# A change to a kernel

A Trainium2 kernel in raw Bass. Each change is traced through the code before it is run; then its result is given, and at the end why.

## The inputs

From the reference program:

~~~python
kernel_name = 'mk_xattn_seq_d1_seqx_r2_59d396'
~~~

The reference program's inputs, by name, type and shape:

~~~text
x: float32 [16, 100, 640]
ctx_768: float32 [16, 722, 384]
L0_xattn_Wq: float32 [640, 640]
L0_xattn_Wk: float32 [384, 640]
L0_xattn_Wv: float32 [384, 640]
L0_xattn_Wq_ca: float32 [4, 640]
L0_xattn_Wk_ca: float32 [384, 640]
L0_xattn_Wv_ca: float32 [384, 640]
L0_xattn_Wout: float32 [640, 640]
L0_xattn_b_out: float32 [640]
~~~

## The kernel

This version passes the check below. Parts that the changes do not touch are left out, as marked.

~~~python
from contextlib import ExitStack
import concourse.bass as bass
from concourse import mybir
F32 = mybir.dt.float32
F32R = mybir.dt.float32r
ALU = mybir.AluOpType
ACT = mybir.ActivationFunctionType
AX = mybir.AxisListType
B, S, H = 16, 100, 640
HEADS = 8
D = H // HEADS
C = 384
T = 4
KEYS = 722 - T
NT = B * S
R = HEADS * S
HT = HEADS * T
ST = 3 * HT
SCALE = float(D) ** -0.5
CT = C // 128
FT = H // 128
KT = 6
KP = (KEYS + KT - 1) // KT
KPAD = KT * KP
HALF = KPAD // 2
RH = R // 2
GT = 4 * S
STK = 3 * D // 2
EX = STK - D
SLOTS = 4
def pieces(f):
    found = []
    for h in range(HEADS):
        lo, hi = max(128 * f, D * h), min(128 * (f + 1), D * (h + 1))
        if lo < hi:
            found.append((h, lo - D * h, lo - 128 * f, hi - lo))
# ... lines 37 to 52 left out
def build(nc, x, xT, encT, encN, caT, asel, Wq, WqT, Wk, Wv, WqcaBD, Wkca, Wvca, Wout, bout, out):
    q_d = nc.dram_tensor("q_split", [2, H, NT], F32R).ap()
    g_d = nc.dram_tensor("g_split", [2, HT, NT], F32R).ap()
    v2_d = nc.dram_tensor("v2_split", [2, B, T, H], F32R).ap()
    m_d = nc.dram_tensor("m_split", [FT, 128, B, 2, HT], F32R).ap()
    hs_d = nc.dram_tensor("hs_all", [H, NT], F32).ap()
    program(nc, x, xT, encT, encN, caT, asel, Wq, WqT, Wk, Wv, WqcaBD, Wkca, Wvca, Wout, bout, out,
            q_d, g_d, v2_d, m_d, hs_d)
def program(nc, x, xT, encT, encN, caT, asel, Wq, WqT, Wk, Wv, WqcaBD, Wkca, Wvca, Wout, bout, out,
            q_d, g_d, v2_d, m_d, hs_d):
    with ExitStack() as ctx:
        def sb(name, shape, dt=F32):
            return ctx.enter_context(nc.sbuf_tensor(name, shape, dt))
        def pair(name, shape):
            return [sb(f"{name}_{p}", shape, F32R) for p in "hl"]
        def sem(name):
            return ctx.enter_context(nc.semaphore(name))
# ... lines 70 to 75 left out
        ident, headmask = sb("ident", [128, 128]), sb("headmask", [ST, HEADS])
        Wv_s = pair("Wv", [128, CT, H])
        wk_keep = sb("Wk_keep", [128, 2 * CT * H], F32R)
        eT_keep = sb("encT_keep", [128, 2 * CT * KEYS], F32R)
        Wk_s = [wk_keep[:, p * CT * H:(p + 1) * CT * H].rearrange("p (c n) -> p c n", c=CT) for p in range(2)]
        Wo_s = [t[:, 0:FT * H].rearrange("p (c n) -> p c n", c=FT) for t in (wk_keep, eT_keep)]
        eT = [eT_keep[:, p * CT * KEYS:(p + 1) * CT * KEYS].rearrange("p (c k) -> p c k", c=CT) for p in range(2)]
        encT_raw, enc_raw = sb("encT_raw", [128, CT * KEYS]), sb("enc_raw", [128, KT * C])
        rawT = encT_raw[:, :].rearrange("p (c k) -> p c k", c=CT)
        rawN = enc_raw[0:KP, :].rearrange("p (k c) -> p k c", k=KT)
        eN_keep = [sb(f"encN_{p}", [128, KT * C], F32R) for p in "hl"]
        eN = [t[0:KP, :].rearrange("p (k c) -> p k c", k=KT) for t in eN_keep]
        kT_keep = sb("kT", [128, 4 * KEYS], F32R)
        kT = [[kT_keep[:, (2 * j + p) * KEYS:(2 * j + p + 1) * KEYS] for p in range(2)] for j in range(2)]
        kst_keep = sb("kstack", [128, 2 * SLOTS * KEYS], F32R)
        kst = kst_keep[0:STK, :].rearrange("p (a j k) -> p a j k", a=2, j=SLOTS)
        P_keep = sb("probs", [128, PRING * KPAD])
        P = [P_keep[:, j * KPAD:(j + 1) * KPAD] for j in range(PRING)]
        PT_keep = pair("PT", [128, KT, R])
        PT = [t[0:KP, :, :] for t in PT_keep]
        UT_keep = sb("UT", [128, CT * 8 * S], F32R)
        UT = UT_keep[:, 0:CT * 8 * S].rearrange("p (c h a n) -> p c h a n", c=CT, h=4, a=2)
        qst = pair("qstack", [STK, HEADS, S])
        hs = sb("hs", [D, RH])
        negmax, total, inv = sb("negmax", [S, HEADS]), sb("total", [S, HEADS]), sb("inv", [S, HEADS])
        xs = [t[:, :].rearrange("p (c n) -> p c n", c=FT) for t in pair("xTb", [128, FT * S])]
        ar, As = sb("a_raw", [ST, S]), sb("a", [ST, S], F32R)
        g = sb("g_in", [ST, S], F32R)
        gbd = sb("gbd", [ST, HEADS, S], F32R)
        v2_keep = sb("v2bd", [128, H], F32R)
        v2 = v2_keep[0:ST, :]
        Mbd = sb("Mbd", [128, FT, 3, 2 * HT], F32R)
        fmask = sb("fmask", [128, FT, 3])
        XM_keep = sb("XM", [128, HEADS * 2 * HT], F32R)
        XM = XM_keep[0:S, :].rearrange("p (h n) -> p h n", h=HEADS)
        P1_keep = sb("P1", [128, HEADS * S])
# ... lines 112 to 119 stand in the diff
        st1 = sb("st1", [S, 3, HEADS])
        st2 = sb("st2", [S, 3, HEADS])
        def wq_tile(p, c, j0, n):
            if c < CT:
                return Wv_s[p][:, c, j0 * 128:(j0 + n) * 128]
            if p == 1 and c == FT - 1 and j0 >= 3:
                return v2_keep[:, (j0 - 3) * 128 + 2 * FT * HT:(j0 - 3 + n) * 128 + 2 * FT * HT]
            at = (2 * (c - CT) + p) * H
            return UT_keep[:, at + j0 * 128:at + (j0 + n) * 128]
        def wq_cuts(p, c):
            return ((0, 3), (3, 2)) if p == 1 and c == FT - 1 else ((0, 5),)
        wg = [v2_keep[:, p * FT * HT:(p + 1) * FT * HT].rearrange("p (c n) -> p c n", c=FT) for p in range(2)]
        ca_s = [XM_keep[:, p * CT * B * T:(p + 1) * CT * B * T].rearrange("p (c n) -> p c n", c=CT) for p in range(2)]
        wkca = [kst_keep[:, p * CT * H:(p + 1) * CT * H].rearrange("p (c n) -> p c n", c=CT) for p in range(2)]
        wvca = Wk_s
# ... lines 135 to 141 stand in the diff
        MST = 2 * B * HT
        mst = [kT_keep[:, j * MST:(j + 1) * MST] for j in range(2)]
        xT_s = [[[PT_keep[p][:, c, HALFCOLS] if g % 2 == 0 else eN_keep[p][:, c * GT:(c + 1) * GT]
                  for c in range(FT)] for p in range(2)] for g in range(GROUPS)]
        first_head = [f * 128 // D for f in range(FT)]
        wq_raw = [P_keep[:, c * H:(c + 1) * H] if c < CT else encT_raw[:, (c - CT) * H:(c - CT + 1) * H]
                  for c in range(FT)]
        wg_raw = encT_raw[:, 2 * H:2 * H + FT * HT].rearrange("p (c n) -> p c n", c=FT)
        ca_raw = encT_raw[:, 3 * H:3 * H + CT * B * T].rearrange("p (c n) -> p c n", c=CT)
        wkca_raw = wk_raw = P_keep[:, 0:CT * H].rearrange("p (c n) -> p c n", c=CT)
        wvca_raw = wv_raw = encT_raw[:, 0:CT * H].rearrange("p (c n) -> p c n", c=CT)
        x_raw = [enc_raw[:, c * GT:(c + 1) * GT] for c in range(FT)]
        SLOT3 = (0, 1, 2, 3, 5, 4)
        def q_out(g, j, p):
            rows = slice(0, 128 if j < FT else HT)
            return PT_keep[p][rows, j, 0:GT] if g < 3 else PT_keep[p][rows, SLOT3[j], HALFCOLS]
        psS = [ctx.enter_context(nc.psum_tensor(f"psS{j}", [128, 2, 512], F32)) for j in range(2)]
        psT = ctx.enter_context(nc.psum_tensor("psT", [128, 2, 512], F32))
        psB = ctx.enter_context(nc.psum_tensor("psB", [128, 2, 512], F32))
        def ps_q(g, j):
            six = (psS[0][:, 0], psS[0][:, 1], psS[1][:, 0], psS[1][:, 1], psT[:, 0], psT[:, 1])
            three = (psT[:, 1], psB[:, 1], psT[:, 0])
            bank = six[j] if g == 0 else (three[j % 3] if g < 3 else psB[:, 1])
            return bank[0:(128 if j < FT else HT), 0:GT]
# ... lines 166 to 172 left out
        products_done = "scores pt u kp hsp b2s b2t xm b2c b2t2 cmm"
        exps_and_highs = "exp pthi uhi khi hscopy b2exp p1hi xmcopy xmhi b2exp2 p2hi encThi encNhi wohi chi"
        steps_and_lows = """negmax inv norm ptlo ulo klo hs b2max b2sub b2sum b2inv b2norm p1lo xmadd xmlo
            c2copy c2add c2max c2sub c2sum c2inv c2norm p2lo clo csum cres ready"""
# ... lines 177 to 203 left out
        def slot(t, k, n=1):
            return t[:, k * H:(k + n) * H]
        HW = H // 2
# ... lines 207 to 216 left out
        def hs_parts():
            return psT[0:D, :, 0:4 * S].rearrange("d b (h a n) -> d b h a n", h=2, a=2)
        def heads4(ap):
            return ap.rearrange("p (h n) -> p h n", h=4)
        def halves(ap):
            return ap.rearrange("p (a k) -> p a k", a=2)
        with nc.Block() as block:
            @block.sync
            def _(sp):
# ... lines 226 to 228 left out
                def load_q(b, first=False):
                    free("scores", HEADS * b, first)
                    for p in range(2):
                        q3 = q_d[p].rearrange("(h d) n -> d h n", d=D)[:, :, bass.ds(b * S, S)]
                        sp.dma_start(raw(qst[p][0:D, :, :]), raw(q3)).then_inc(s["qin"], 16)
                        qh = q_d[0].rearrange("(h d) n -> d h n", d=D)[p * EX:(p + 1) * EX, :, bass.ds(b * S, S)]
                        sp.dma_start(raw(qst[p][D:STK, :, :]), raw(qh)).then_inc(s["qin"], 16)
# ... lines 236 to 239 left out
                def load_ga(b, first=False):
                    free("gbd", b, first)
                    for k, p in enumerate((0, 1, 0)):
                        sp.dma_start(raw(g[k * HT:(k + 1) * HT, :]), raw(g_d[p][:, bass.ds(b * S, S)]))\
# ... lines 244 to 259 left out
                def lift(b, f, heads=range(HEADS), first=False):
                    wait_apart(sp, s["klo"], FT * b + f + 1, s["passed_sp"])
                    for h, r0, a0, n in pieces(f):
# ... lines 263 to 267 left out
                        high = kT[f % 2][0][a0:a0 + n, :].rearrange("p (o k) -> p o k", o=1)
                        sp.dma_start(raw(kst[r0:r0 + n, :, j, :]), raw(high.to_broadcast([n, 2, KEYS])))\
                          .then_inc(s_lift[f, h], 16)
                        for p, r, m in low_pieces(r0, n):
                            sp.dma_start(raw(kst[D + r - EX * p:D + r - EX * p + m, p, j, :]),
                                         raw(kT[f % 2][1][a0 + r - r0:a0 + r - r0 + m, :])).then_inc(s_lift[f, h], 16)
                def load_v2(b):
                    for k, p in enumerate((0, 0, 1)):
                        src = v2_d[p][bass.ds(b, 1)].to_broadcast([HEADS, T, H])
                        sp.dma_start(raw(v2[k * HT:(k + 1) * HT, :]), raw(src)).then_inc(s["v2in"], 16)
                def store_hs(b, half):
                    wait_apart(sp, s["hs"], 2 * b + half + 2, s["passed_sp"])
                    dst = hs_d.rearrange("(a h d) n -> a d h n", a=2, d=D)[half][:, :, bass.ds(b * S, S)]
# ... lines 281 to 283 left out
                def load_heads(h, n):
                    sp.dma_start(hraw[:, 0:n, :], WqT[h * D:(h + n) * D, :].rearrange("(h d) n -> d h n", d=D))\
# ... lines 286 to 430 left out
                sp.dma_start(bias, bout.rearrange("(o n) -> o n", o=1).to_broadcast([128, H])).then_inc(s["bias"], 16)
# ... lines 432 to 454 left out
            def _(pool):
                def spread_g(b, first=False):
# ... lines 457 to 467 left out
                    low = slice(2 * HT, ST)
                    nc.gpsimd.tensor_tensor(As[low, :], ar[low, :], As[low, :], ALU.subtract).then_inc(s["a"], 1)
                    pool.wait_ge(s["a"], b + 1)
                def split_x(b, first=False):
# ... lines 472 to 476 left out
                    nc.gpsimd.tensor_tensor(xs[1], xr, xs[0], ALU.subtract).then_inc(s["xlo"], 1)
# ... lines 478 to 486 left out
                def encT_low(b):
                    for c in range(PARTS):
                        pool.wait_ge(s["encThi"], PARTS * (b - 1) + c + 1)
                        nc.gpsimd.tensor_tensor(eT[1][:, c, :], rawT[:, c, :], eT[0][:, c, :],
                                                ALU.subtract).then_inc(s["encT"], 1)
                        pool.wait_ge(s["encT"], PARTS * (b - 1) + c + 1)
                def enc_low(b):
                    for c in range(PARTS):
                        ks = slice(c * KQ, (c + 1) * KQ)
                        pool.wait_ge(s["encNhi"], PARTS * b + c + 1)
                        nc.gpsimd.tensor_tensor(eN[1][:, ks, :], rawN[:, ks, :], eN[0][:, ks, :],
                                                ALU.subtract).then_inc(s["encN"], 1)
# ... lines 499 to 512 left out
                def enc0_low():
                    for c in range(CT):
                        pool.wait_ge(s["enc0hi"], c + 1)
                        nc.gpsimd.tensor_tensor(eT[1][:, c, :], rawT[:, c, :], eT[0][:, c, :],
                                                ALU.subtract).then_inc(s["enc0lo"], 1)
                        pool.wait_ge(s["enc0lo"], c + 1)
                def wv_low():
                    for c in range(CT):
                        pool.wait_ge(s["wvhi"], c + 1)
                        nc.gpsimd.tensor_tensor(Wv_s[1][:, c, :], wv_raw[:, c, :], Wv_s[0][:, c, :],
                                                ALU.subtract).then_inc(s["wvlo"], 1)
                        pool.wait_ge(s["wvlo"], c + 1)
                nc.gpsimd.memset(ident[:, :], 0.0).then_inc(s["const"], 1)
                nc.gpsimd.memset(headmask[:, :], 1.0).then_inc(s["const"], 1)
                pool.wait_ge(s["const"], 2)
                nc.gpsimd.affine_select(out=ident[:, :], in_=ident[:, :], compare_op=ALU.not_equal, fill=1.0,
                                        base=0, pattern=[[-1, 128]], channel_multiplier=1).then_inc(s["const"], 1)
                done = 3
                for k in range(3):
                    block = headmask[k * HT:(k + 1) * HT, :]
# ... lines 533 to 541 left out
                for c in range(FT):
                    for op in (dict(base=128 * c - D * first_head[c], pattern=[[-D, 3]], channel_multiplier=1),
                               dict(base=D - 1 - 128 * c + D * first_head[c], pattern=[[D, 3]], channel_multiplier=-1)):
# ... lines 545 to 570 left out
                def wo_low(c):
                    pool.wait_ge(s["wohi"], c + 1)
                    nc.gpsimd.tensor_tensor(Wo_s[1][:, c, :], wo_raw(c), Wo_s[0][:, c, :],
                                            ALU.subtract).then_inc(s["wolo"], 1)
# ... lines 575 to 582 left out
            def _(pe):
                def scores(i, h):
# ... lines 585 to 595 left out
                    for half in range(2):
                        k0 = half * (KEYS - HALF)
                        for p in range(2):
                            mm = pe.matmul(psS[score_slot[h]][0:S, half, 0:HALF], qst[p][:, h, :],
                                           kst[:, p, h % SLOTS, k0:k0 + HALF], start=(p == 0), stop=(p == 1))
                    mm.then_inc(s["scores"], 1)
                def keys(b, f, first=False):
# ... lines 603 to 616 left out
                    for half in range(2):
                        k0 = half * (KEYS - HALF)
                        j = 0
                        for c in range(CT):
                            for w, e in products(Wk_s, eT):
                                mm = pe.matmul(keys_in(f, first)[:, half, 0:HALF], w[:, c, f * 128:(f + 1) * 128],
                                               e[:, c, k0:k0 + HALF], start=(j == 0), stop=(j == 3 * CT - 1))
                                j += 1
                    mm.then_inc(s["kp"], 1)
                def turn(i, h, first=False):
# ... lines 627 to 633 left out
                    for k in range(KT):
                        mm = pe.transpose(psT[0:KP, k // 3, (k % 3) * S:(k % 3 + 1) * S],
                                          P[h % PRING][0:S, k * KP:(k + 1) * KP], ident[0:S, 0:S])
                    mm.then_inc(s["pt"], 1)
                def context(i, u, first=False):
# ... lines 639 to 649 left out
                    for k in range(KT):
                        for e, a in products(eN, PT):
                            mm = pe.matmul(psB[:, 1, 0:RH], e[:, k, c * 128:(c + 1) * 128],
                                           a[:, k, half * RH:(half + 1) * RH], start=(j == 0), stop=(j == 3 * KT - 1))
                            j += 1
                    mm.then_inc(s["u"], 1)
                def values(i, half, last=False):
# ... lines 657 to 665 left out
                    for h in range(4):
                        hh = slice((4 * half + h) * D, (4 * half + h + 1) * D)
                        both = psT[0:D, h // 2, (h % 2) * 2 * S:(h % 2 + 1) * 2 * S]
                        o = psT[0:D, h // 2, (h % 2) * 2 * S:(h % 2) * 2 * S + S]
                        def high(c):
                            return pe.matmul(both, Wv_s[0][:, c, hh], UT[:, c, h, :, :].rearrange("p a n -> p (a n)"),
                                             start=(c == 0), stop=(c == CT - 1))
                        for c in range(CT - 1):
                            high(c)
                        for c in range(CT):
                            pe.matmul(o, Wv_s[1][:, c, hh], UT[:, c, h, 0, :], start=False, stop=False)
                        pe.matmul(o, v2[:, hh], P2T[:, :], start=False, stop=False)
                        mm = high(CT - 1)
                    mm.then_inc(s["hsp"], 1)
                def b2_scores(i, half, first=False):
                    if half == 0:
# ... lines 682 to 688 stand in the diff
                              gbd[:, 4 * half:4 * half + 4, :].rearrange("p h j -> p (h j)"),
                              start=True, stop=True).then_inc(s["b2s"], 1)
                def b2_turn(i, half):
                    if half == 0:
                        pe.wait_ge(s["b2norm"], i + 1)
                        if isinstance(i, int) and i == 0:
                            pe.wait_ge(s["const"], 20)
                    else:
                        pe.wait_ge(s["p1lo"], 2 * i + 1)
                    for h in range(4):
                        mm = pe.transpose(psB[0:S, 0, h * S:(h + 1) * S], P1[:, 4 * half + h, :], ident[0:S, 0:S])
                    mm.then_inc(s["b2t"], 1)
                def b2_xm(i):
                    pe.wait_ge(s["p1lo"], 2 * i + 2)
                    pe.wait_ge(s["xlo"], i + 1)
                    pe.wait_ge(s["mbd"], 3 * i + 3)
                    o = psB[0:S, 0, :].rearrange("p (h n) -> p h n", h=HEADS)
                    for c, n in ((0, 3), (2, 3), (4, 2), (1, 3), (3, 3)):
                        hh = slice(first_head[c], first_head[c] + n)
                        pe.matmul(o[:, hh, :], xs[0][:, c, :], Mbd[:, c, 0:n, :], start=(c == 0), stop=False)
                    for c, n in ((0, 2), (1, 3), (2, 2), (3, 3), (4, 2)):
                        hh = slice(first_head[c], first_head[c] + n)
                        mm = pe.matmul(o[:, hh, 0:HT], xs[1][:, c, :], Mbd[:, c, 0:n, 0:HT], start=False,
                                       stop=(c == FT - 1))
# ... lines 713 to 729 stand in the diff
                    if first:
                        pe.wait_ge(s["wolo"], FT)
                        pe.wait_ge(s["exp"], HEADS * B)
                    else:
                        pe.wait_ge(s["csum"], 2 * r + j - 1)
                    for half in range(2):
                        k = 0
                        for c in range(FT):
                            for a, w in products(hsT[j], Wo_s):
                                mm = pe.matmul(psS[j][0:n, half, 0:HW], a[:, c, 0:n], w[:, c, half * HW:(half + 1) * HW],
                                               start=(k == 0), stop=(k == 3 * FT - 1))
                                k += 1
                    mm.then_inc(s["cmm"], 1)
                def query(g, j):
# ... lines 744 to 752 left out
                    for c in range(FT):
# ... lines 754 to 756 left out
                        for a, b in products(w, xT_s[g]):
                            mm = pe.matmul(ps_q(g, j), a, b[c], start=(n == 0), stop=(n == 3 * FT - 1))
                            n += 1
                    mm.then_inc(s["q"], 1)
                def first_queries():
                    for c in range(FT):
                        pe.wait_ge(s["wqlo"], c + 1 + (c == FT - 1))
                        pe.wait_ge(s["xTlo"], c + 1)
                        for j in range(FT):
                            w = [wq_tile(p, c, j, 1) for p in range(2)]
                            for n, (a, b) in enumerate(products(w, xT_s[0])):
                                mm = pe.matmul(ps_q(0, j), a, b[c], start=(c == 0 and n == 0),
                                               stop=(c == FT - 1 and n == 2))
                            if c == FT - 1:
                                mm.then_inc(s["q"], 1)
                    pe.wait_ge(s["wlo"], 1)
                    n = 0
                    for c in range(FT):
                        for a, b in products(wg, xT_s[0]):
                            mm = pe.matmul(ps_q(0, FT), a[:, c, :], b[c], start=(n == 0), stop=(n == 3 * FT - 1))
                            n += 1
                    mm.then_inc(s["q"], 1)
                def ca_keys():
                    pe.wait_ge(s["wlo"], 3)
                    for h in range(HEADS):
                        n = 0
                        for c in range(CT):
                            for w, a in products(wkca, ca_s):
                                mm = pe.matmul(psB[0:D, 0, h * B * T:(h + 1) * B * T], w[:, c, h * D:(h + 1) * D],
                                               a[:, c, :], start=(n == 0), stop=(n == 3 * CT - 1))
                                n += 1
                    mm.then_inc(s["k2"], 1)
                def ca_values():
                    pe.wait_ge(s["wlo"], 4)
                    for j in range(2):
# ... lines 792 to 794 left out
                        for c in range(CT):
                            for a, w in products(ca_s, wvca):
                                mm = pe.matmul(psB[0:B * T, 1 - j, 0:320], a[:, c, :], w[:, c, j * 320:(j + 1) * 320],
                                               start=(n == 0), stop=(n == 3 * CT - 1))
                                n += 1
                        mm.then_inc(s["v2"], 1)
                def m_head(h):
# ... lines 802 to 805 left out
                    for c in range(FT):
                        for n, (w, k) in enumerate(products(wqT[h % WRING], k2T)):
                            mm = pe.matmul(ps_m(c)[:, h * B * T:(h + 1) * B * T], w[:, c * 128:(c + 1) * 128],
                                           k[:, h, :], start=(n == 0), stop=(n == 2))
                    mm.then_inc(s["m"], 1)
                def batch(i, first=False, last=False):
# ... lines 812 to 845 left out
                    b2_xm(i)
                    scores(i, 6)
                    if not first:
                        values(i - 1, 1)
                    if not last:
                        keys(i + 1, 0)
                    turn(i, 4, first)
                    scores(i, 7)
                    context(i, 0, first)
                    turn(i, 5)
                    b2_scores2(i)
                    if last:
# ... lines 858 to 871 stand in the diff
                        scores(i + 1, 1)
                first_queries()
                ca_keys()
                ca_values()
# ... lines 876 to 919 left out
            def _(act):
# ... lines 921 to 929 left out
                def pt_high(i, h, first=False):
# ... lines 931 to 936 left out
                    nc.scalar.activation(
                        PT[0][:, :, h * S:(h + 1) * S].rearrange("p (a k) n -> p a k n", a=2),
                        psT[0:KP, :, 0:3 * S].rearrange("p a (k n) -> p a k n", k=3), ACT.Copy).then_inc(s["pthi"], 1)
                def k_high(b, f, first=False):
# ... lines 941 to 948 left out
                    nc.scalar.activation(halves(kT[f % 2][0][:, :]), without_overlap(keys_in(f, first), 128),
                                         ACT.Copy).then_inc(s["khi"], 1)
                def encT_high(b, c):
                    act.wait_ge(s[f"rawT{c}"], 16 * b)
                    nc.scalar.activation(eT[0][:, c, :], rawT[:, c, :], ACT.Copy).then_inc(s["encThi"], 1)
                def enc_high(b, c, first=False):
# ... lines 955 to 958 left out
                    nc.scalar.activation(eN[0][:, ks, :], rawN[:, ks, :], ACT.Copy).then_inc(s["encNhi"], 1)
                def u_high(i, u):
# ... lines 961 to 963 left out
                    nc.scalar.activation(UT[:, u % CT, :, 0, :], heads4(psB[:, 1, 0:RH]), ACT.Copy).then_inc(s["uhi"], 1)
                def hs_copy(i, half):
                    act.wait_ge(s["hsp"], 2 * i + half + 1)
                    act.wait_ge(s["hsout"], 32 * i + 16 * half + 1)
                    nc.scalar.activation(hs[:, :].rearrange("d (b h n) -> d b h n", b=2, h=2),
                                         hs_parts()[:, :, :, 1, :], ACT.Copy).then_inc(s["hscopy"], 1)
                def b2_exp(i):
                    act.wait_ge(s["b2sub"], 2 * i + 2)
# ... lines 972 to 979 stand in the diff
                                         ACT.Copy).then_inc(s["xmcopy"], 1)
                def xm_high(i):
                    act.wait_ge(s["xmadd"], i + 1)
                    wait_later(act, s["b2c"], i)
                    nc.scalar.activation(XM[:, :, 0:HT], xm_sum, ACT.Copy).then_inc(s["xmhi"], 1)
                def b2_exp2(i):
# ... lines 986 to 993 stand in the diff
                def load_x(r, j, n=128):
                    act.dma_start(xin[j][0:n, :], x2[bass.ds((2 * r + j) * 128, n), :]).then_inc(s_x[j], 16)
                def high(r, j, n=128, first=False):
                    act.wait_ge(s_in[j], 16 * r + 16)
                    if first:
                        wait_lifted(act, B, f=4 - j)
                    else:
                        act.wait_ge(s["cmm"], 2 * r + j - 1)
                    nc.scalar.activation(hsT[j][0][:, :, 0:n], hsr[j][:, :, 0:n], ACT.Copy).then_inc(s["chi"], 1)
# ... lines 1003 to 1005 left out
                def wq_high(c):
                    act.wait_ge(s[f"wqin{c}"], 16)
                    nc.scalar.activation(wq_tile(0, c, 0, FT), wq_raw[c], ACT.Copy).then_inc(s["wqhi"], 1)
                def xT_high(g, c):
# ... lines 1010 to 1014 left out
                    nc.scalar.activation(xT_s[g][0][c], x_raw[c], ACT.Copy).then_inc(s["xThi"], 1)
                def weight_high(name, dst, src):
                    act.wait_ge(s[name + "in"], 16)
                    nc.scalar.activation(dst, src, ACT.Copy).then_inc(s["whi"], 1)
                def q_high(g, j):
# ... lines 1020 to 1022 left out
                    nc.scalar.activation(q_out(g, j, 0), ps_q(g, j), ACT.Copy, scale=SCALE).then_inc(s["qhi"], 1)
                def head_high(h):
# ... lines 1025 to 1029 left out
                    nc.scalar.activation(wqT[h % WRING][0], hraw[:, h % 3, :], ACT.Copy).then_inc(s["hhi"], 1)
                def m_high(c):
# ... lines 1032 to 1034 left out
                    nc.scalar.activation(m_view(c, 0), ps_m(c).rearrange("f (h b t) -> f h b t", h=HEADS, b=B),
                                         ACT.Copy).then_inc(s["mhi"], 1)
                def enc0_high(c):
                    if c == 0:
                        act.wait_ge(s["encin"], 16)
                    nc.scalar.activation(eT[0][:, c, :], rawT[:, c, :], ACT.Copy).then_inc(s["enc0hi"], 1)
                def wv_high(c):
# ... lines 1042 to 1044 left out
                    nc.scalar.activation(Wv_s[0][:, c, :], wv_raw[:, c, :], ACT.Copy).then_inc(s["wvhi"], 1)
                def batch(i, first=False, last=False):
# ... lines 1047 to 1103 left out
                        wo_high(3)
                        wo_high(4)
                    pt_high(i, 4, first)
                    expo(i, 7)
                    u_high(i, 0)
                    pt_high(i, 5)
                    if first:
# ... lines 1111 to 1117 stand in the diff
                        high(0, 1, first=True)
# ... lines 1119 to 1131 stand in the diff
                        expo(i + 1, 1)
                for c in range(FT):
                    act.dma_start(x_raw[c], tiled(xT)[:, c, 0:GT]).then_inc(s[f"xT{c}"], 16)
                for c in range(FT):
                    wq_high(c)
                    xT_high(0, c)
                weight_high("wg", v2_keep[:, 0:FT * HT].rearrange("p (c n) -> p c n", c=FT), wg_raw)
# ... lines 1139 to 1147 left out
                nc.scalar.activation(k2T[0], psB[0:D, 0, :].rearrange("d (h n) -> d h n", h=HEADS),
                                     ACT.Copy, scale=SCALE).then_inc(s["k2hi"], 1)
                head_high(1)
                head_high(2)
                for j in range(2):
                    act.wait_ge(s["v2"], j + 1)
                    nc.scalar.activation(v2st[0][:, j * 320:(j + 1) * 320], psB[0:B * T, 1 - j, 0:320],
                                         ACT.Copy).then_inc(s["v2hi"], 1)
# ... lines 1156 to 1174 left out
                nc.scalar.activation(st2[:, 2, :], ident[0:S, 0:HEADS], ACT.Copy).then_inc(s["hsout"], 1)
# ... lines 1176 to 1190 left out
                high(1, 0)
                u_high(B - 1, 2)
                high(1, 1)
# ... lines 1194 to 1197 left out
                high(2, 0)
# ... lines 1199 to 1201 left out
                high(2, 1)
# ... lines 1203 to 1205 left out
                high(3, 0)
# ... lines 1207 to 1211 left out
                high(3, 1)
                store(2, 1)
                load_x(3, 1)
                with act.Fori(3, FULL // 2 - 1) as r:
                    for j in range(2):
                        high(r + 1, j)
                        store(r, j)
                        load_x(r + 1, j)
                high(FULL // 2, 0, REST)
# ... lines 1221 to 1227 left out
            def _(dve):
                def rowmax(i, h):
                    dve.wait_ge(s["scores"], HEADS * i + h + 1)
                    nc.vector.tensor_reduce(negmax[:, h:h + 1], tile_in(h), AX.XY, ALU.max,
# ... lines 1232 to 1238 left out
                def pt_low(i, h):
                    dve.wait_ge(s["pthi"], HEADS * i + h + 1)
                    o = [PT[p][:, :, h * S:(h + 1) * S].rearrange("p (a k) n -> p a k n", a=2) for p in range(2)]
                    nc.vector.tensor_tensor(
                        o[1], psT[0:KP, :, 0:3 * S].rearrange("p a (k n) -> p a k n", k=3), o[0],
                        ALU.subtract).then_inc(s["ptlo"], 1)
                def hs_add(i, half):
                    dve.wait_ge(s["hscopy"], 2 * i + half + 1)
                    v = hs[:, :].rearrange("d (b h n) -> d b h n", b=2, h=2)
                    nc.vector.tensor_tensor(v, hs_parts()[:, :, :, 0, :], v, ALU.add).then_inc(s["hs"], 1)
                def k_low(b, f, first=False):
                    dve.wait_ge(s["khi"], FT * b + f + 1)
                    nc.vector.tensor_tensor(halves(kT[f % 2][1][:, :]), without_overlap(keys_in(f, first), 128),
                                            halves(kT[f % 2][0][:, :]), ALU.subtract).then_inc(s["klo"], 1)
                def u_low(i, u):
                    dve.wait_ge(s["uhi"], 2 * CT * i + u + 1)
                    nc.vector.tensor_tensor(UT[:, u % CT, :, 1, :], heads4(psB[:, 1, 0:RH]), UT[:, u % CT, :, 0, :],
                                            ALU.subtract).then_inc(s["ulo"], 1)
                def b2_less_max(i, half):
                    dve.wait_ge(s["b2s"], 2 * i + half + 1)
                    v = psB[0:S, 0, 0:RH].rearrange("p (h j) -> p h j", h=4)
# ... lines 1260 to 1263 left out
                    nc.vector.tensor_reduce(st1[:, 0, hh], v, AX.X, ALU.max, negate=True).then_inc(s["b2max"], 1)
                    dve.wait_ge(s["b2max"], 2 * i + half + 1)
                    nc.vector.tensor_tensor(
                        P1[:, hh, :], v, st1[:, 0, hh].rearrange("p (h o) -> p h o", o=1).to_broadcast([S, 4, S]),
                        ALU.add).then_inc(s["b2sub"], 1)
                def b2_norm(i):
                    dve.wait_ge(s["b2exp"], i + 1)
                    nc.vector.tensor_reduce(st1[:, 1, :], P1[:, :, :], AX.X, ALU.add).then_inc(s["b2sum"], 1)
                    dve.wait_ge(s["b2sum"], i + 1)
                    nc.vector.reciprocal(st1[:, 2, :], st1[:, 1, :]).then_inc(s["b2inv"], 1)
                    dve.wait_ge(s["b2inv"], i + 1)
                    nc.vector.tensor_tensor(
                        P1[:, :, :], P1[:, :, :],
                        st1[:, 2, :].rearrange("p (h o) -> p h o", o=1).to_broadcast([S, HEADS, S]),
# ... lines 1278 to 1285 stand in the diff
                                            xm_sum, ALU.add).then_inc(s["xmadd"], 1)
                def xm_low(i):
# ... lines 1288 to 1300 stand in the diff
                    dve.wait_ge(s["c2max"], i + 1)
                    nc.vector.tensor_tensor(
                        P2[:, :, :], P2[:, :, :],
                        st2[:, 0, :].rearrange("p (h o) -> p h o", o=1).to_broadcast([S, HEADS, T]),
                        ALU.add).then_inc(s["c2sub"], 1)
                def b2_norm2(i):
                    dve.wait_ge(s["b2exp2"], i + 1)
                    nc.vector.tensor_reduce(st2[:, 1, :], P2[:, :, :], AX.X, ALU.add).then_inc(s["c2sum"], 1)
                    dve.wait_ge(s["c2sum"], i + 1)
                    nc.vector.reciprocal(st2[:, 2, :], st2[:, 1, :]).then_inc(s["c2inv"], 1)
                    dve.wait_ge(s["c2inv"], i + 1)
                    nc.vector.tensor_tensor(
                        P2x3[:, :, :, :], P2[:, :, :].rearrange("p (o h) t -> p o h t", o=1).to_broadcast([S, 3, HEADS, T]),
                        st2[:, 2, :].rearrange("p (o h u) -> p o h u", o=1, u=1).to_broadcast([S, 3, HEADS, T]),
                        ALU.mult).then_inc(s["c2norm"], 1)
# ... lines 1316 to 1322 stand in the diff
                    nc.vector.tensor_tensor(hsT[j][1][:, :, 0:n], hsr[j][:, :, 0:n], hsT[j][0][:, :, 0:n],
                                            ALU.subtract).then_inc(s["clo"], 1)
                def finish(r, j, n=128, first=False):
                    dve.wait_ge(s["cmm"], 2 * r + j + 1)
                    if not first:
                        dve.wait_ge(s_st[j], 16 * r)
                    v = [halves(t[0:n, 0:H]) for t in (res[j], bias, xin[j])]
                    nc.vector.tensor_tensor(v[0], psS[j][0:n, :, 0:HW], v[1], ALU.add).then_inc(s["csum"], 1)
                    dve.wait_ge(s["csum"], 2 * r + j + 1)
                    dve.wait_ge(s_x[j], 16 * r + 16)
                    nc.vector.tensor_tensor(v[0], v[0], v[2], ALU.add).then_inc(s["cres"], 1)
                def wq_low(c):
                    dve.wait_ge(s["wqhi"], c + 1)
                    for j0, n in wq_cuts(1, c):
                        cols = slice(j0 * 128, (j0 + n) * 128)
                        nc.vector.tensor_tensor(wq_tile(1, c, j0, n), wq_raw[c][:, cols], wq_tile(0, c, j0, n),
                                                ALU.subtract).then_inc(s["wqlo"], 1)
                def xT_low(g, c):
                    dve.wait_ge(s["xThi"], FT * g + c + 1)
                    nc.vector.tensor_tensor(xT_s[g][1][c], x_raw[c], xT_s[g][0][c], ALU.subtract)\
                      .then_inc(s["xTlo"], 1)
                def weight_low(n, dst, src):
                    dve.wait_ge(s["whi"], n)
                    nc.vector.tensor_tensor(dst[1], src, dst[0], ALU.subtract).then_inc(s["wlo"], 1)
                def q_low(g, j):
                    dve.wait_ge(s["qhi"], NP * g + j + 1)
                    nc.vector.scalar_tensor_tensor(out=q_out(g, j, 1), in0=ps_q(g, j), scalar=SCALE,
                                                   in1=q_out(g, j, 0), op0=ALU.mult,
                                                   op1=ALU.subtract).then_inc(s["qlo"], 1)
                def head_low(h):
                    dve.wait_ge(s["hhi"], h + 1)
                    nc.vector.tensor_tensor(wqT[h % WRING][1], hraw[:, h % 3, :], wqT[h % WRING][0],
                                            ALU.subtract).then_inc(s["hlo"], 1)
                def m_low(c):
                    dve.wait_ge(s["mhi"], c + 1)
                    nc.vector.tensor_tensor(m_view(c, 1), ps_m(c).rearrange("f (h b t) -> f h b t", h=HEADS, b=B),
                                            m_view(c, 0), ALU.subtract).then_inc(s["mlo"], 1)
                def batch(i, first=False, last=False):
# ... lines 1361 to 1365 left out
                    k_low(i, 3)
# ... lines 1367 to 1374 left out
                    pt_low(i, 0)
# ... lines 1376 to 1379 left out
                    k_low(i, 4)
                    pt_low(i, 1)
# ... lines 1382 to 1386 left out
                    pt_low(i, 2)
# ... lines 1388 to 1397 left out
                    pt_low(i, 3)
# ... lines 1399 to 1403 left out
                    if not first:
                        hs_add(i - 1, 1)
                    xm_low(i)
                    norm(i, 6)
                    if not last:
                        k_low(i + 1, 0)
                    pt_low(i, 4)
                    rowmax(i, 7)
                    u_low(i, 0)
                    pt_low(i, 5)
# ... lines 1414 to 1427 stand in the diff
                    if last:
                        dve.wait_ge(s["bias"], 16)
                    if last:
                        finish(0, 0, first=True)
# ... lines 1432 to 1437 stand in the diff
                        rowmax(i + 1, 1)
                for c in range(FT):
                    wq_low(c)
                    xT_low(0, c)
# ... lines 1442 to 1449 left out
                nc.vector.scalar_tensor_tensor(out=k2T[1].rearrange("d h n -> d (h n)"), in0=psB[0:D, 0, :],
                                               scalar=SCALE, in1=k2T[0].rearrange("d h n -> d (h n)"),
                                               op0=ALU.mult, op1=ALU.subtract).then_inc(s["k2lo"], 1)
                head_low(1)
                head_low(2)
                for j in range(2):
                    cols = slice(j * 320, (j + 1) * 320)
                    dve.wait_ge(s["v2hi"], j + 1)
                    nc.vector.tensor_tensor(v2st[1][:, cols], psB[0:B * T, 1 - j, 0:320], v2st[0][:, cols],
                                            ALU.subtract).then_inc(s["v2lo"], 1)
# ... lines 1460 to 1469 left out
                k_low(0, 0, first=True)
                q_low(1, 2)
                k_low(0, 1, first=True)
                q_low(1, 3)
                k_low(0, 2, first=True)
# ... lines 1475 to 1489 left out
                low(1, 0)
                finish(0, 1, first=True)
                u_low(B - 1, 2)
                low(1, 1)
# ... lines 1494 to 1496 left out
                low(2, 0)
                finish(1, 1)
                u_low(B - 1, 4)
                low(2, 1)
                finish(2, 0)
                u_low(B - 1, 5)
                low(3, 0)
                finish(2, 1)
                hs_add(B - 1, 1)
                low(3, 1)
                with dve.Fori(3, FULL // 2 - 1) as r:
                    for j in range(2):
                        finish(r, j)
                        low(r + 1, j)
                finish(FULL // 2 - 1, 0)
                low(FULL // 2, 0, REST)
                finish(FULL // 2 - 1, 1)
                finish(FULL // 2, 0, REST)
def kernel(x, ctx_768, L0_xattn_Wq, L0_xattn_Wk, L0_xattn_Wv, L0_xattn_Wq_ca, L0_xattn_Wk_ca, L0_xattn_Wv_ca,
# ... lines 1516 to 1528 left out
    wg = _np.zeros((H, HT), x.dtype)
    for h in range(HEADS):
        wg[h * D:(h + 1) * D, h * T:(h + 1) * T] = Wq_ca[:, h * D:(h + 1) * D].T
    laid = {
        "x": x,
        "xT": x.reshape(NT, H).T,
# ... lines 1535 to 1554 left out
    args.append(nc.dram_tensor("out_0_dram", (B, S, H), F32, kind="ExternalOutput").ap())
# ... lines 1556 to 1558 left out
~~~

## The check

Each version is built for the chip and then run in the instruction-level simulator with its race detector on. The run must end, and the outputs must be finite and agree with the reference within bounds. A version can fail by a data race, a semaphore race, a deadlock, NaN or inf, wrong values, a read of memory that it has not written, or a refusal by the build. The simulator fills memory that was never written with NaN and refuses most reads of bytes that still belong to an earlier tile.

## Change 1, to the kernel above

~~~diff
--- before.py
+++ after.py
@@ -112,8 +112,10 @@
         P1 = P1_keep[0:S, :].rearrange("p (h j) -> p h j", h=HEADS)
         xr = P1_keep[:, 3 * S:8 * S].rearrange("p (c n) -> p c n", c=FT)
         xm_sum = P1_keep[0:S, 0:HEADS * HT].rearrange("p (h n) -> p h n", h=HEADS)
-        P1T_keep = pair("P1T", [128, HEADS * S])
-        P1T = [t[0:S, :].rearrange("p (h j) -> p h j", h=HEADS) for t in P1T_keep]
+        c2_parts = P1_keep[0:2 * HT, 0:2 * S]
+        P1T_keep = sb("P1T", [128, HEADS * 2 * S], F32R)
+        P1T_both = P1T_keep[0:S, :].rearrange("p (h n) -> p h n", h=HEADS)
+        P1T = [P1T_both[:, :, p * S:(p + 1) * S] for p in range(2)]
         P2 = sb("P2", [S, HEADS, T])
         P2x3 = sb("P2x3", [S, 3, HEADS, T])
         P2T = sb("P2T", [ST, S], F32R)
@@ -135,7 +137,7 @@
         k2T = [kst_keep[0:D, 2 * CT * H + p * HEADS * B * T:2 * CT * H + (p + 1) * HEADS * B * T]
                .rearrange("d (h n) -> d h n", h=HEADS) for p in range(2)]
         WRING = 4
-        wqT = [[P1T_keep[p][0:D, 0:H] for p in range(2)]] + \
+        wqT = [[P1T_keep[0:D, p * HEADS * S:p * HEADS * S + H] for p in range(2)]] + \
             [[kst_keep[0:D, (2 * r + p) * H:(2 * r + p + 1) * H] for p in range(2)] for r in range(WRING - 1)]
         hraw = P_keep[0:D, 0:3 * H].rearrange("d (h n) -> d h n", h=3)
         v2st = [qst[p][0:B * T, :, :].rearrange("n h j -> n (h j)")[:, 0:H] for p in range(2)]
@@ -682,7 +684,7 @@
                         pe.wait_ge(s["gbd"], i + 1)
                         pe.wait_ge(s["a"], i + 1)
                         if not first:
-                            pe.wait_ge(s["p2lo"], i)
+                            pe.wait_ge(s["c2add"], i)
                     else:
                         pe.wait_ge(s["b2sub"], 2 * i + 1)
                     pe.matmul(psB[0:S, 0, 0:RH], As[:, :],
@@ -713,17 +715,17 @@
                     mm.then_inc(s["xm"], 1)
                 def b2_scores2(i):
                     pe.wait_ge(s["xmlo"], i + 1)
-                    def high(h):
-                        return pe.matmul(psB[0:S, 0, 0:2 * HT], P1T[0][:, h, :], XM[:, h, :],
-                                         start=(h == 0), stop=(h == HEADS - 1))
-                    for h in range(HEADS - 1):
-                        high(h)
                     for h in range(HEADS):
-                        pe.matmul(psB[0:S, 0, 0:HT], P1T[1][:, h, :], XM[:, h, 0:HT], start=False, stop=False)
-                    high(HEADS - 1).then_inc(s["b2c"], 1)
+                        mm = pe.matmul(psB[0:2 * HT, 0, 0:2 * S], XM[:, h, :], P1T_both[:, h, :],
+                                       start=(h == 0), stop=(h == HEADS - 1))
+                    mm.then_inc(s["b2c"], 1)
+                def b2_turn_parts(i):
+                    pe.transpose(psB[0:S, 0, 0:2 * HT], c2_parts[:, 0:S], ident[0:2 * HT, 0:2 * HT])
+                    pe.transpose(psB[0:S, 0, 2 * HT:3 * HT], c2_parts[0:HT, S:2 * S], ident[0:HT, 0:HT])\
+                      .then_inc(s["b2t2"], 1)
                 def b2_turn2(i):
                     pe.wait_ge(s["c2norm"], i + 1)
-                    pe.transpose(psB[0:ST, 0, 0:S], P2x3[:, :, :, :].rearrange("p k h t -> p (k h t)"),
+                    pe.transpose(psB[0:ST, 0, RH:RH + S], P2x3[:, :, :, :].rearrange("p k h t -> p (k h t)"),
                                  ident[0:S, 0:S]).then_inc(s["b2t2"], 1)
                 def tile(r, j, n=128, first=False):
                     pe.wait_ge(s["clo"], 2 * r + j + 1)
@@ -858,14 +860,16 @@
                         tile(0, 0, first=True)
                     if not last:
                         keys(i + 1, 1)
+                    pe.wait_ge(s["c2copy"], i + 1)
                     turn(i, 6)
-                    b2_turn2(i)
+                    b2_turn_parts(i)
                     if not last:
                         keys(i + 1, 2)
                     turn(i, 7)
                     if not last:
                         b2_scores(i + 1, 0)
                     context(i, 1)
+                    b2_turn2(i)
                     if not last:
                         scores(i + 1, 0)
                         b2_scores(i + 1, 1)
@@ -972,8 +976,7 @@
                     nc.scalar.activation(P1[:, :, :], P1[:, :, :], ACT.Exp).then_inc(s["b2exp"], 1)
                 def b2_pt_high(i, half):
                     act.wait_ge(s["b2t"], 2 * i + half + 1)
-                    nc.scalar.activation(P1T[0][:, 4 * half:4 * half + 4, :].rearrange("p h j -> p (h j)"),
-                                         psB[0:S, 0, 0:RH], ACT.Copy).then_inc(s["p1hi"], 1)
+                    nc.scalar.activation(P1T[0][:, 4 * half:4 * half + 4, :], heads4(psB[0:S, 0, 0:RH]), ACT.Copy).then_inc(s["p1hi"], 1)
                 def xm_copy(i):
                     act.wait_ge(s["xm"], i + 1)
                     nc.scalar.activation(xm_sum, psB[0:S, 0, :].rearrange("p (h n) -> p h n", h=HEADS)[:, :, HT:2 * HT],
@@ -986,8 +989,8 @@
                     act.wait_ge(s["c2sub"], i + 1)
                     nc.scalar.activation(P2[:, :, :], P2[:, :, :], ACT.Exp).then_inc(s["b2exp2"], 1)
                 def b2_pt2_high(i):
-                    act.wait_ge(s["b2t2"], i + 1)
-                    nc.scalar.activation(P2T[:, :], psB[0:ST, 0, 0:S], ACT.Copy).then_inc(s["p2hi"], 1)
+                    act.wait_ge(s["b2t2"], 2 * i + 2)
+                    nc.scalar.activation(P2T[:, :], psB[0:ST, 0, RH:RH + S], ACT.Copy).then_inc(s["p2hi"], 1)
                 def wo_high(c):
                     act.wait_ge(s["woin0" if c < 3 else "woin1"], 16)
                     nc.scalar.activation(Wo_s[0][:, c, :], wo_raw(c), ACT.Copy).then_inc(s["wohi"], 1)
@@ -1111,7 +1114,6 @@
                         wv_high(0)
                     if last:
                         high(0, 0, first=True)
-                    b2_exp2(i)
                     if not last:
                         k_high(i + 1, 1)
                     if last:
@@ -1119,13 +1121,14 @@
                     if first:
                         wv_high(1)
                     pt_high(i, 6)
-                    b2_pt2_high(i)
+                    b2_exp2(i)
                     if first:
                         wv_high(2)
                     if not last:
                         k_high(i + 1, 2)
                     pt_high(i, 7)
                     u_high(i, 1)
+                    b2_pt2_high(i)
                     if not last:
                         expo(i + 1, 0)
                         b2_exp(i + 1)
@@ -1278,8 +1281,8 @@
                         ALU.mult).then_inc(s["b2norm"], 1)
                 def b2_pt_low(i, half):
                     dve.wait_ge(s["p1hi"], 2 * i + half + 1)
-                    o = [P1T[p][:, 4 * half:4 * half + 4, :].rearrange("p h j -> p (h j)") for p in range(2)]
-                    nc.vector.tensor_tensor(o[1], psB[0:S, 0, 0:RH], o[0], ALU.subtract).then_inc(s["p1lo"], 1)
+                    o = [P1T[p][:, 4 * half:4 * half + 4, :] for p in range(2)]
+                    nc.vector.tensor_tensor(o[1], heads4(psB[0:S, 0, 0:RH]), o[0], ALU.subtract).then_inc(s["p1lo"], 1)
                 def xm_add(i):
                     dve.wait_ge(s["xmcopy"], i + 1)
                     nc.vector.tensor_tensor(xm_sum, psB[0:S, 0, :].rearrange("p (h n) -> p h n", h=HEADS)[:, :, 0:HT],
@@ -1288,13 +1291,14 @@
                     dve.wait_ge(s["xmhi"], i + 1)
                     nc.vector.tensor_tensor(XM[:, :, HT:2 * HT], xm_sum, XM[:, :, 0:HT], ALU.subtract)\
                       .then_inc(s["xmlo"], 1)
+                def c2_copy(i):
+                    dve.wait_ge(s["b2c"], i + 1)
+                    nc.vector.tensor_copy(c2_parts, psB[0:2 * HT, 0, 0:2 * S]).then_inc(s["c2copy"], 1)
                 def b2_less_max2(i):
-                    dve.wait_ge(s["b2c"], i + 1)
-                    nc.vector.tensor_copy(P2[:, :, :], psB[0:S, 0, HT:2 * HT].rearrange("p (h t) -> p h t", h=HEADS))\
-                      .then_inc(s["c2copy"], 1)
-                    dve.wait_ge(s["c2copy"], i + 1)
-                    nc.vector.tensor_tensor(P2[:, :, :], psB[0:S, 0, 0:HT].rearrange("p (h t) -> p h t", h=HEADS),
-                                            P2[:, :, :], ALU.add).then_inc(s["c2add"], 1)
+                    dve.wait_ge(s["b2t2"], 2 * i + 1)
+                    nc.vector.tensor_reduce(P2[:, :, :].rearrange("p h t -> p (h t)"),
+                                            psB[0:S, 0, 0:3 * HT].rearrange("p (k n) -> p n k", k=3),
+                                            AX.X, ALU.add).then_inc(s["c2add"], 1)
                     dve.wait_ge(s["c2add"], i + 1)
                     nc.vector.tensor_reduce(st2[:, 0, :], P2[:, :, :], AX.X, ALU.max, negate=True)\
                       .then_inc(s["c2max"], 1)
@@ -1316,7 +1320,7 @@
                 def b2_pt2_low(i):
                     dve.wait_ge(s["p2hi"], i + 1)
                     low = slice(HT, 2 * HT)
-                    nc.vector.tensor_tensor(P2T[low, :], psB[low, 0, 0:S], P2T[low, :],
+                    nc.vector.tensor_tensor(P2T[low, :], psB[low, 0, RH:RH + S], P2T[low, :],
                                             ALU.subtract).then_inc(s["p2lo"], 1)
                 def low(r, j, n=128):
                     dve.wait_ge(s["chi"], 2 * r + j + 1)
@@ -1414,14 +1418,14 @@
                     if last:
                         low(0, 0)
                     norm(i, 7)
+                    c2_copy(i)
+                    if last:
+                        low(0, 1)
+                    if not last:
+                        k_low(i + 1, 1)
+                    pt_low(i, 6)
                     b2_less_max2(i)
                     b2_norm2(i)
-                    if last:
-                        low(0, 1)
-                    if not last:
-                        k_low(i + 1, 1)
-                    pt_low(i, 6)
-                    b2_pt2_low(i)
                     if not last:
                         k_low(i + 1, 2)
                     pt_low(i, 7)
@@ -1432,6 +1436,7 @@
                     if not last:
                         b2_less_max(i + 1, 0)
                     u_low(i, 1)
+                    b2_pt2_low(i)
                     if not last:
                         rowmax(i + 1, 0)
                         b2_less_max(i + 1, 1)
~~~

### Trace

1. Hunks in order.
   - Buffers: `c2_parts = P1_keep[0:64, 0:200]`. `P1T` becomes one [128, 1600] tile, with high and low parts 200 columns apart per head. `wqT[0]` moves to columns 0:640 and 800:1440.
   - PE `b2_scores`: the non-first wait changes from `p2lo` to `c2add`.
   - PE `b2_scores2`: operands swap; output is psB bank 0, [0:64, 0:200]. New `b2_turn_parts`. `b2_turn2` output moves to columns 400:500.
   - PE batch: a wait on `c2copy` before `turn(i, 6)`; `b2_turn2` moves after `context(i, 1)`.
   - ACT: `b2_pt_high` gets new views; `b2_pt2_high` waits `b2t2` at 2i+2 and reads 400:500; `b2_exp2` and `b2_pt2_high` move later.
   - DVE: `b2_pt_low` views, new `c2_copy`, a reduce in `b2_less_max2`, `b2_pt2_low` at 400:500, new batch order.

2. Is the algebra kept? Each head gives XM[100, 64] transposed times P1T_both[100, 200]. Rows 0:32 and 32:64 are XM high and low; columns 0:100 and 100:200 are P1 high and low. `b2_turn_parts` puts high·high and low·high at 0:64, and XM high with P1 low at 64:96. The reduce over `(k n) -> n k`, k=3, sums the same three products. The unused low·low block is never transposed. Values agree.

3. Are shapes and operands legal? The output is 200 fp32 columns in one bank, with 100 contraction rows. The transposes take [64, 100] and [32, 100] with identities 64 and 32, giving [100, 64] and [100, 32]. `c2_copy` is VectorE from PSUM fp32 to SBUF. `b2_pt2_low` has one PSUM input, on partitions 32:64. `P1T` was two tiles of 800 columns and is now 1600, so the size is unchanged; `wqT` ends at 1440. All fit.

4. Do `c2_parts` bytes collide? Columns 0:200 lie under `xm_sum` (0:256) and outside `xr` (300:800). `xm_low` is the last printed reader of `xm_sum`; `xmlo` gates `b2_scores2`, whose `b2c` gates `c2_copy`. The next printed writer is `b2_less_max(i + 1, 0)`, which needs `b2s` from `b2_scores(i+1, 0)`. That waits `c2add` at i+1, after both transposes. Closed by `pe.wait_ge(s["c2add"], i)`.

5. Semaphore counts. `b2t2` rises twice a batch: for i=0 parts give 1 and turn2 gives 2; for i=7, 15 and 16; for i=15, 31 and 32. The DVE wait is 2i+1 and the ACT wait 2i+2, matching PE order. `c2copy` and `c2add` rise once a batch. The counts hold.

6. Is there a cycle? PE waits `c2copy` before `turn(i, 6)`. DVE reaches `c2_copy` after `norm(i, 7)`, fed by `scores(i, 7)` and `expo(i, 7)`, both earlier. ACT does `pt_high(i, 6)`, then `b2_exp2`; DVE does `pt_low(i, 6)`, then `b2_less_max2`, fed by `b2_turn_parts` right after `turn(i, 6)`. `b2_turn2` needs `c2norm`, which DVE reaches before its waits on `b2s` and `uhi`. ACT `u_high(i, 1)` needs only `context(i, 1)`, before `b2_turn2`. No cycle appears in the printed order.

7. What went with `p2lo`? Formerly `b2_scores(i+1, 0)` started only after `b2_pt2_low(i)`, so the softmax tail had finished with bank 0. Now it starts at `c2add`, while turn2, p2hi and p2lo of batch i are still to come in the same bank. Bytes 0:400 and 400:500 are disjoint. Is the bank also kept apart?

8. Take i=0. PE issues `b2_scores(1, 0)` (writes 0:400), `context(0, 1)` (bank 1), then `b2_turn2(0)`, writing psB[0:96, 0, 400:500]. Its only printed wait is `c2norm >= 1`. DVE raises `c2norm`, then runs `k_low(1, 2)`, `pt_low(0, 7)` and `b2_less_max(1, 0)`, which reads psB[0:100, 0, 0:400] twice. Nothing printed makes `b2_turn2(0)` wait for `b2sub`; only the later `b2_scores(1, 1)` does. The waits of `context` are left out. Its PSUM bank is 1, and its printed product needs PT and eN, so no printed line links it to `b2sub`. PE write and DVE read in bank 0, quadrants 0 to 2, are unordered.

9. A second pair: after `b2_turn2(0)`, PE runs `scores(1, 0)` and then `b2_scores(1, 1)`, writing psB[0:100, 0, 0:400] after only `b2sub >= 3`. ACT `b2_pt2_high(0)` reads psB[0:96, 0, 400:500] after `b2t2 >= 2`; DVE `b2_pt2_low(0)` reads it after `p2hi`. `b2sub` 3 comes from `b2_less_max(1, 0)`, before `u_low(0, 1)` and `b2_pt2_low(0)` on DVE. No printed line orders the PE write behind either read.

10. A third: ACT's read in `b2_pt2_high(0)` and DVE's reads in `b2_less_max(1, 0)` share the bank with no wait between them. The Trainium skill (PSUM — Partial Sum Buffer) says two engines on one bank and 32-partition quadrant collide even at disjoint columns, read against read included, and that access must be guarded by bank and quadrant. Elsewhere the printed code chains such readers: `pt_low` waits `pthi`, `u_low` waits `uhi`, `hs_add` waits `hscopy`.

11. Does clearing hurt the values? `start=True` in `b2_scores(i+1, 1)` clears written bits over the bank, not data, and nothing accumulates onto 400:500. The transposed data stays until `b2_xm(i+1)` overwrites it, which needs `p1lo` at 2i+4, after `b2_pt2_low(i)` on DVE. Byte contents are safe.

12. Remaining reuse. `P2x3` is rewritten in batch i+1 after `b2_pt2_low(i)`, so behind `b2t2`. `P2T` is rewritten after `b2t2` 2i+2, with the printed `values(i - 1, 1)` earlier on PE, whose matmuls finish in order. `P2` is overwritten by the reduce only after the prior `c2norm` on the same queue and its waits. These hold.

13. Ranking: algebra, counts, bytes and progress close. The open fault is bank 0 of psB, shared by `b2_turn2`, `b2_pt2_high` and `b2_pt2_low` of batch i with the scores of batch i+1, first possible at i=0 in steps 8 to 10. The forecast is a PSUM bank conflict reported as a data race; the main doubt is whether the conflict is judged by bank or by bytes.

Verdict before the run: it fails with a data race (chance of passing: 33 in 100).

### Result

The version failed with a data race.

~~~text
PsumBankConflict: PSUM bank conflict (core 0): DVE READ(psB) and the earlier PE WRITE(psB) both use PSUM bank 6, partitions 0-31, and nothing orders them: the earlier instruction is PE instruction #862 and engine DVE is only synchronized with PE instructions through #843.
Prior Instruction I-1970 :  PE Matmult wait:S[s_c2norm]>=1 out=[dt.float32@psB_set+400:[[1024, 96], [1, 100]]] in=[dt.float32@ident_set:[[128, 100], [1, 100]], dt.float32@P2x3_set:[[96, 100], [1, 96]]] start_tensor_calc=True stop_tensor_calc=True is_transpose=True tile_size=(128, 128) tile_position=(0, 0)  update:S[s_b2t2]++1
Current Instruction I-4284 : DVE TensorReduce wait:S[s_xlo]>=2 out=[dt.float32@st1_set:[[24, 100], [1, 4]]] in=[dt.float32@psB_set:[[1024, 100], [100, 4], [1, 100]]] op=AluOpType.max axis=AxisListType.X negate=True  update:S[s_b2max]++1
~~~

## Trying a fix

Step 8 found this: PE #862 is `b2_turn2(0)`, writing psB bank 0 at 400 after `c2norm>=1`; the DVE TensorReduce with `xlo>=2` is `b2_less_max(1, 0)`, ordered only through #843. The `b2sub` and `p2lo` waits mend this and the pairs of steps 9 and 10.

~~~diff
--- before.py
+++ after.py
@@ -870,7 +870,10 @@
                         b2_scores(i + 1, 0)
                     context(i, 1)
+                    if not last:
+                        pe.wait_ge(s["b2sub"], 2 * i + 3)
                     b2_turn2(i)
                     if not last:
                         scores(i + 1, 0)
+                        pe.wait_ge(s["p2lo"], i + 1)
                         b2_scores(i + 1, 1)
                         scores(i + 1, 1)
~~~

`b2sub` at 2i+3 ends both DVE score reads before `b2_turn2(i)`; `b2t2` and `p2hi` chain the tail's reads, and `p2lo` at i+1 ends them before `b2_scores(i + 1, 1)`. DVE reaches both counts from earlier PE work, and the last batch skips both waits, so no cycle shows. Left-out waits counted on the old `b2t2` or on the old order remain the main risk; passing is likely. Chance of passing: 78 in 100.

The patched version passed the check.

The run confirms that the two waits order bank 0 of psB for the simulator; the patched version was not run on a chip. The patch cures the reported pair, and by the printed lines those of steps 9 and 10, though no run tested either wait alone. `b2_scores(i + 1, 1)` gives up its overlap with the softmax tail. The cause's reading of `xlo>=2` as batch 1 rests partly on left-out lines.

## Why change 1 failed

The deciding rule, in the message and on the Trainium skill's page "PSUM — Partial Sum Buffer", is that a PE write and a DVE read of one bank and quadrant must be ordered, whatever the columns. Before the change, `pe.wait_ge(s["p2lo"], i)` held the next batch's `b2_scores` behind the whole softmax tail. The change lets `b2_scores(i + 1, 0)` start at `c2add` and moves `b2_turn2(i)` behind it, so the `b2s` that `b2_less_max(i + 1, 0)` waits for is raised before that transpose.

On a chip, an overlap of the two would do harm: the page gives `PSUM_COLLISION`, status 1004 and wrong reads. This was not run.

The trace in hindsight. Steps 7 and 8, which decide the verdict, hold. Step 1 misstates the `P1T` layout: the heads are 200 columns apart, while the high and low parts of one head are `S`, 100 columns, apart; the verdict does not rest on it. Step 8 decided it, resting in part on the left-out waits of `context`; the message settles that, saying that nothing orders the two. Step 13's doubt, bank or bytes, is settled: the columns do not meet and the checker still refused. The pairs in steps 9 and 10 were not reported. In the patched version `b2_scores(i + 1, 1)` waits `p2lo`, and `b2_turn2(i)`, on whose `b2t2` the ACT read waits, comes after `b2sub`.

To carry over. When a wait is weakened so that the next batch may enter a PSUM bank while the old batch's tail still uses it, list every engine's access to that bank and quadrant and find an ordering for each pair of accesses by different engines; disjoint columns do not count.
